# A change to a kernel

A Trainium2 kernel in Tile for eight cores. Each change is traced through the code before it is run; then its result is given, and at the end why.

## The inputs

From the reference program:

~~~python
kernel_name = 'mk_conv_attn_hybrid_d2_conv_nchw512_r2_a7524b'
~~~

The reference program's inputs, by name, type and shape, before any split over the cores:

~~~text
x: bfloat16 [2, 256, 32, 32]
L0_conv_norm_w: bfloat16 [256]
L0_conv_norm_b: bfloat16 [256]
L0_conv_wq: bfloat16 [256, 256]
L0_conv_bq: bfloat16 [256]
L0_conv_wk: bfloat16 [256, 256]
L0_conv_bk: bfloat16 [256]
L0_conv_wv: bfloat16 [256, 256]
L0_conv_bv: bfloat16 [256]
L0_conv_wp: bfloat16 [256, 256]
L0_conv_bp: bfloat16 [256]
L1_attn_Wq: bfloat16 [256, 256]
L1_attn_bq: bfloat16 [256]
L1_attn_Wk: bfloat16 [256, 256]
L1_attn_bk: bfloat16 [256]
L1_attn_Wv: bfloat16 [256, 256]
L1_attn_bv: bfloat16 [256]
L1_attn_Wo: bfloat16 [256, 256]
L1_attn_bo: bfloat16 [256]
L1_ffn_Wg: bfloat16 [256, 8]
L1_ffn_bg: bfloat16 [8]
L1_ffn_W1: bfloat16 [8, 256, 384]
L1_ffn_b1: bfloat16 [8, 384]
L1_ffn_W2: bfloat16 [8, 384, 256]
L1_ffn_b2: bfloat16 [8, 256]
~~~

## The kernel

This version passes the check below.

~~~python
import math
import ml_dtypes
import numpy as np
from concourse import bass, mybir
from concourse.libnrt import PhysicalAddress, get_dma_mask_from_physical, logical_to_physical_core_id
N, C, P = 1024, 256, 128
AF = mybir.ActivationFunctionType
ALU = mybir.AluOpType
AX = mybir.AxisListType
F32, BF, HF = mybir.dt.float32, mybir.dt.bfloat16, mybir.dt.float16
NB = ml_dtypes.bfloat16
GROUPS = [list(range(8))]
def input_shard_spec():
    return {"x": ("core_a", None, None, None)}
def _freqs():
    g = np.arange(256)
    even = 2 * g
    even[0] = 512
    odd = 2 * g + 1
    return [even, odd]
def _tables():
    fr = _freqs()
    t = np.arange(512).reshape(4, P)
    fwd = np.zeros((P, 2, 2, 4, 256))
    for par in range(2):
        ang = 2 * np.pi * ((t[:, :, None] * fr[par][None, None, :]) % N) / N
        fwd[:, par, 0] = np.cos(ang).transpose(1, 0, 2)
        fwd[:, par, 1] = np.sin(ang).transpose(1, 0, 2)
    fwd[:, 0, 1, :, 0] = 0.0
    f = np.stack([fr[j // 2][(j % 2) * P : (j % 2 + 1) * P] for j in range(4)], 1)
    w = np.where(f == 512, 1.0, 2.0) / 32.0
    blk = np.arange(9)
    a = 2 * np.pi * ((f[:, :, None] * blk) % 8) / 8
    ca, sa = np.cos(a) * w[:, :, None], np.sin(a) * w[:, :, None]
    t1 = np.stack([ca, -sa], 1)
    t2 = np.stack([-sa, -ca], 1)
    tw = np.stack([t1, t2], 1)
    tw = np.repeat(tw[:, :, :, :, None, :], 2, axis=4)
    r = np.arange(P)
    ang = 2 * np.pi * ((f[:, :, None] * r) % N) / N
    inv = np.stack([np.cos(ang), np.sin(ang)], 1)
    return fwd, tw, inv
def kernel(tc, ins, outs):
    nc = tc.nc
    out = outs[0]
    V, S, G, T, SY = nc.vector, nc.scalar, nc.gpsimd, nc.tensor, nc.sync
    ET = mybir.EngineType
    fwd_np, tw_np, inv_np = _tables()
    gn_np = np.kron(np.eye(16), np.ones((8, 8)) / 8.0)
    sel_np = np.kron(np.eye(2), np.ones((9, 9)))
    msk_np = np.tile(np.eye(9)[:, 0:8], (2, 1))[:, :, None] * sel_np[:, None, :]
    gn_d = nc.inline_tensor(np.concatenate([gn_np, gn_np / 2], 1).astype(np.float32), name="c_gn")
    tk_d = nc.inline_tensor(np.concatenate([msk_np.reshape(18, 144), np.kron(np.eye(2), np.eye(9)[:, 0:1])], 1).astype(np.float32), name="c_tk")
    ident_d = nc.inline_tensor(np.concatenate([np.eye(P), np.eye(P)[::-1]], 1).astype(np.float16), name="c_ident")
    identb_d = nc.inline_tensor(np.eye(P).astype(NB), name="c_identb")
    fwd_d = nc.inline_tensor(fwd_np.astype(np.float16), name="c_fwd")
    ti_np = np.concatenate([tw_np.reshape(P, -1), inv_np.reshape(P, -1)], 1)
    TW = tw_np.reshape(P, -1).shape[1]
    ti_d = nc.inline_tensor(ti_np.astype(np.float16), name="c_ti")
    wbuf = nc.dram_tensor("wbuf", [8, 18, P], HF)
    cwd = nc.dram_tensor("cwd", [4, 256], HF)
    from contextlib import ExitStack
    with ExitStack() as es:
        sb = es.enter_context(tc.sbuf_pool(name="sb", bufs=1))
        wk = es.enter_context(tc.sbuf_pool(name="wk", bufs=2))
        psT = es.enter_context(tc.psum_pool(name="psT", bufs=2))
        psA = es.enter_context(tc.psum_pool(name="psA", bufs=4))
        psB = es.enter_context(tc.psum_pool(name="psB", bufs=2))
        es.enter_context(tc.manual_schedule(engines={ET.PE, ET.Activation, ET.DVE, ET.SP}))
        _n = [0]
        def tile(shape, dt=HF, name=None):
            _n[0] += 1
            return sb.tile(shape, dt, name=name or f"t{_n[0]}")
        def pa(shape, dt=F32):
            _n[0] += 1
            return psA.tile(shape, dt, name=f"pa{_n[0]}", tag="a")
        def pb(shape, dt=F32):
            _n[0] += 1
            return psB.tile(shape, dt, name=f"pb{_n[0]}", tag="b")
        def mm(o, l, r, st, sp):
            T.matmul(o, l, r, start=st, stop=sp, skip_group_check=True)
        def cp(eng, o, i):
            if eng is S:
                S.copy(o, i)
            else:
                eng.tensor_copy(o, i)
        def collective(dst, src, **kw):
            with tc.collective(replica_groups=GROUPS, shared_outs=[dst], sems=1) as cc:
                (recv,) = cc.sems
                inc = cc.remote_dma_broadcast_einops(dst, src, remote_sem=recv, **kw)
                cc.wait_inc(recv, inc, acquire=[dst])
        nhalf = tile([P, 2], F32, name="nhalf")
        G.memset(nhalf[:], -0.5)
        eps = tile([P, 1], F32, name="eps")
        G.memset(eps[:], 1e-5)
        nident = tile([P, P], name="nident")
        zeros = tile([P, 512], name="zeros")
        V.memset(zeros[:], 0.0)
        vpid = V.partition_id()
        def warm(n, pool=None):
            if n:
                d = (pool or pb)([P, 512])
                for _ in range(n):
                    mm(d[:], zeros[:, 0:P], zeros[:], True, True)
        x_d = ins["x"][0].rearrange("(t p) h w -> p t (h w)", p=P)
        x_sb = tile([P, 2, N], BF, name="x_sb")
        x_loc = tile([P, 2, 256], BF, name="x_loc")
        ident2 = tile([P, 2 * P], name="ident2")
        ident, flip = ident2[:, 0:P], ident2[:, P : 2 * P]
        identb = tile([P, P], BF, name="identb")
        gnt = tile([P, 2 * P], F32, name="gnt")
        rowsA = tile([4, P], BF, name="rowsA")
        rowsC = tile([4, P], BF, name="rowsC")
        rowsB = tile([26, P], BF, name="rowsB")
        dume = tile([P, 1], F32, name="dume")
        xp = lambda t, h: dict(out=x_sb[:, t, h * 512 : h * 512 + 512], in_=x_d[:, t, h * 512 : h * 512 + 512])
        SY.dma_start(**xp(0, 0))
        S.dma_start(**xp(1, 0))
        SY.dma_start(**xp(0, 1))
        SY.dma_start(**xp(1, 1))
        S.activation(dume[:], zeros[:, 0:1], AF.Exp)
        gpid = G.partition_id()
        def rows(dst, names):
            for k, nm in enumerate(names):
                G.dma_start(out=dst[2 * k : 2 * k + 2, :], in_=ins[nm].rearrange("(t p) -> t p", p=P))
        rows(rowsA, ["L0_conv_norm_w", "L0_conv_norm_b"])
        G.dma_start(out=x_loc[:], in_=x_d[:, :, bass.ds((gpid % 4) * 256, 256)])
        rows(rowsC, ["L0_conv_bq", "L0_conv_bv"])
        G.dma_start(out=rowsB[0:2, :], in_=ins["L1_attn_bv"].rearrange("(t p) -> t p", p=P))
        G.dma_start(out=rowsB[2:26, :], in_=ins["L1_ffn_b1"].rearrange("x (t p) -> (x t) p", p=P))
        SY.dma_start(out=identb[:], in_=identb_d[:, :])
        SY.dma_start(out=gnt[:], in_=gn_d[:, :])
        def w2(name, eng):
            t = tile([P, 2, 256], BF, name="w_" + name)
            eng.dma_start(out=t[:], in_=ins[name].rearrange("(t p) c -> p t c", p=P))
            return t
        wk0 = w2("L0_conv_wk", SY)
        wq0 = w2("L0_conv_wq", SY)
        wp0 = w2("L0_conv_wp", SY)
        wv0 = w2("L0_conv_wv", SY)
        SY.dma_start(out=ident2[:], in_=ident_d[:, :])
        bpb = tile([P, 256], BF, name="bpb")
        bob = tile([P, 256], BF, name="bob")
        bgb = tile([P, 8], BF, name="bgb")
        b2_sb = tile([8, 256], BF, name="b2_sb")
        wg = tile([P, 2, 8], BF, name="wg")
        tkt = tile([18, 146], F32, name="tkt")
        SY.dma_start(out=bpb[:], in_=ins["L0_conv_bp"][:].unsqueeze(0).to_broadcast([P, 256]))
        wq1 = w2("L1_attn_Wq", SY)
        wk1 = w2("L1_attn_Wk", SY)
        wv1 = w2("L1_attn_Wv", SY)
        wo1 = w2("L1_attn_Wo", SY)
        SY.dma_start(out=bob[:], in_=ins["L1_attn_bo"][:].unsqueeze(0).to_broadcast([P, 256]))
        fwd = tile([P, 2, 2, 4, 256], name="fwd")
        for par in range(2):
            SY.dma_start(out=fwd[:, par], in_=fwd_d[:, par])
        ti = tile([P, ti_np.shape[1]], name="ti")
        SY.dma_start(out=ti[:], in_=ti_d[:, :])
        SY.dma_start(out=tkt[:], in_=tk_d[:, :])
        SY.dma_start(out=wg[:], in_=ins["L1_ffn_Wg"].rearrange("(t p) x -> p t x", p=P))
        SY.dma_start(out=bgb[:], in_=ins["L1_ffn_bg"][:].unsqueeze(0).to_broadcast([P, 8]))
        SY.dma_start(out=b2_sb[:], in_=ins["L1_ffn_b2"][:, :])
        w1 = [tile([P, 2, 384], BF, name=f"w1_{x}") for x in range(8)]
        w2_ = [tile([P, 3, 256], BF, name=f"w2_{x}") for x in range(8)]
        def stream(xs):
            for x in xs:
                SY.dma_start(out=w1[x][:], in_=ins["L1_ffn_W1"][x].rearrange("(t p) h -> p t h", p=P))
                SY.dma_start(out=w2_[x][:], in_=ins["L1_ffn_W2"][x].rearrange("(t p) e -> p t e", p=P))
        stream(range(2))
        twt = ti[:, 0:TW].rearrange("p (z ri j b k) -> p z ri j b k", z=2, ri=2, j=4, b=2)
        inv = ti[:, TW:].rearrange("p (ri j r) -> p ri j r", ri=2, j=4)
        st6 = tile([P, 3, 6], F32, name="st6")
        mv = tile([P, 2, 2], F32, name="mv")
        av = tile([P, 2], F32, name="av")
        junk = tile([P, 512], name="junk")
        S.activation(junk[:], x_sb[:, 1, 0:512], AF.Identity, scale=1.0 / 512, accum_out=av[:, 0:1])
        S.activation(junk[:], x_sb[:, 1, 0:512], AF.Square, scale=512**-0.5, accum_out=av[:, 1:2])
        V.bn_stats(st6[:, 0, :], x_sb[:, 0, 0:512])
        V.bn_stats(st6[:, 1, :], x_sb[:, 0, 512:])
        V.bn_stats(st6[:, 2, :], x_sb[:, 1, 512:])
        V.bn_aggr(mv[:, 0, :], st6[:, 0:2, :].rearrange("p a b -> p (a b)"))
        V.bn_aggr(mv[:, 1, :], st6[:, 2, :])
        for t in range(2):
            V.scalar_tensor_tensor(mv[:, t, 1:2], mv[:, t, 0:1], mv[:, t, 0:1], mv[:, t, 1:2], ALU.mult, ALU.add)
        def transp(srct, dst_fn, eng):
            for m in range(2):
                tp = pb([P, 256], BF)
                for k in range(2):
                    T.transpose(tp[:, k * P : k * P + P], srct[:, k, m * P : m * P + P], identb[:])
                dst_fn(m, tp, eng)
        warm(8, pa)
        gps = pb([P, 2, 2])
        mm(gps[:, 1, :], gnt[:, P : 2 * P], av[:], True, False)
        for t in range(2):
            mm(gps[:, t, :], gnt[:, t * P : t * P + P], mv[:, t, :], False, t == 1)
        gm2 = tile([P, 2], F32, name="gm2")
        gvar = tile([P, 2], F32, name="gvar")
        gmn = tile([P, 2], F32, name="gmn")
        V.tensor_copy(gmn[:], gps[:, :, 0])
        V.tensor_tensor(gm2[:], gmn[:], gmn[:], ALU.mult)
        V.scalar_tensor_tensor(gvar[:], gps[:, :, 1], 1e-6, gm2[:], ALU.add, ALU.subtract)
        grs = tile([P, 2], F32, name="grs")
        G.tensor_tensor(grs[:], gvar[:], nhalf[:], ALU.pow)
        colp = pb([P, 4], BF)
        T.transpose(colp[:], rowsA[:], identb[0:4, 0:4])
        cols = tile([P, 4], F32, name="cols")
        S.copy(cols[:], colp[:])
        nmw = tile([P, 2], F32, name="nmw")
        V.scalar_tensor_tensor(nmw[:], gmn[:], -1.0, cols[:, 0:2], ALU.mult, ALU.mult)
        warm(1, pa)
        atp = pa([P, 2, 256])
        for m in range(2):
            for k in range(2):
                mm(atp[:, m, :], wk0[:, k, m * P : m * P + P], wq0[:, k, :], k == 0, k == 1)
        at = tile([P, 2, 256], name="at")
        S.activation(at[:], atp[:], AF.Copy, scale=1.0 / 16)
        wpT = tile([P, 2, 256], name="wpT")
        transp(wp0, lambda m, tp, e: cp(e, wpT[:, m, :], tp[:]), S)
        warm(2, pa)
        colpC = pb([P, 4], BF)
        T.transpose(colpC[:], rowsC[:], identb[0:4, 0:4])
        colsb = tile([P, 4], BF, name="colsb")
        S.copy(colsb[:], colpC[:])
        dp = pb([P, 2])
        for m in range(2):
            for k in range(2):
                mm(dp[:, m : m + 1], wk0[:, k, m * P : m * P + P], colsb[:, k : k + 1], k == 0, k == 1)
        dcol = tile([P, 2], name="dcol")
        S.activation(dcol[:], dp[:], AF.Copy, scale=1.0 / 16)
        pvp = pa([P, 2, 256])
        for m in range(2):
            for k in range(2):
                mm(pvp[:, m, :], wv0[:, k, m * P : m * P + P], wpT[:, k, :], k == 0, k == 1)
        pvT = tile([P, 2, 256], name="pvT")
        vrb = tile([P, 256], name="vrb")
        S.activation(nident[:], ident, AF.Copy, scale=-1.0 / 256)
        ga = tile([P, 2], F32, name="ga")
        gb = tile([P, 2], F32, name="gb")
        V.tensor_tensor(ga[:], grs[:], cols[:, 0:2], ALU.mult)
        for t in range(2):
            V.scalar_tensor_tensor(gb[:, t : t + 1], nmw[:, t : t + 1], grs[:, t : t + 1], cols[:, 2 + t : 3 + t], ALU.mult, ALU.add)
        h_sb = tile([P, 2, N], name="h_sb")
        h_loc = tile([P, 2, 256], name="h_loc")
        def norm(dst, srct, t):
            V.tensor_scalar(dst, srct, ga[:, t : t + 1], gb[:, t : t + 1], ALU.mult, ALU.add)
        for t in range(2):
            norm(h_loc[:, t, :], x_loc[:, t, :], t)
        for t in range(2):
            norm(h_sb[:, t, 0:256], x_sb[:, t, 0:256], t)
        for t in range(2):
            G.tensor_scalar(h_sb[:, t, 512:1024], x_sb[:, t, 512:1024], ga[:, t : t + 1], gb[:, t : t + 1], ALU.mult, ALU.add)
        gp = [pa([P, 256]) for _ in range(2)]
        for k in range(2):
            for m in range(2):
                mm(gp[m][:], at[:, k, m * P : m * P + P], h_loc[:, k, :], k == 0, k == 1)
        crp = pb([P, 256])
        for k in range(2):
            mm(crp[:], dcol[:, k : k + 1].to_broadcast([P, P]), h_loc[:, k, :], k == 0, k == 1)
        g_sb = tile([P, 2, 256], name="g_sb")
        crb = tile([P, 256], name="crb")
        S.copy(g_sb[:, 0, :], gp[0][:])
        V.tensor_copy(g_sb[:, 1, :], gp[1][:])
        S.copy(crb[:], crp[:])
        S.copy(pvT[:], pvp[:])
        vrp = pb([P, 256])
        for k in range(2):
            mm(vrp[:], colsb[:, 2 + k : 3 + k].to_broadcast([P, P]), wpT[:, k, :], k == 0, k == 1)
        S.copy(vrb[:], vrp[:])
        for t in range(2):
            norm(h_sb[:, t, 256:512], x_sb[:, t, 256:512], t)
        st = tile([P, 2, 8], F32, name="st")
        e_sb = tile([P, 8, 256], name="e_sb")
        vp_sb = tile([P, 8, 256], name="vp_sb")
        def smm(o, its):
            for u, it in enumerate(its):
                for k in range(2):
                    mm(o[:, u, :], h_sb[:, k, it * P : it * P + P], g_sb[:, k, :], k == 0 and u == 0, False)
            mm(o[:], ident, crb[:].unsqueeze(1).to_broadcast([P, len(its), 256]), False, True)
            V.tensor_reduce(st[:, 0, its[0] : its[-1] + 1], o[:], AX.X, ALU.max, negate=True)
            for u, it in enumerate(its):
                S.activation(e_sb[:, it, :], o[:, u, :], AF.Exp, bias=st[:, 0, it : it + 1], accum_out=st[:, 1, it : it + 1])
        for it in range(8):
            smm(pa([P, 1, 256]), [it])
        colpB = pb([P, 26], BF)
        T.transpose(colpB[:], rowsB[:], identb[0:26, 0:26])
        b1c = tile([P, 24], F32, name="b1c")
        bvc = tile([P, 2], BF, name="bvc")
        str_ = tile([P, 8, 16], F32, name="str_")
        collective(str_[:], st[:].rearrange("p a b -> p (a b)"), repeat="R p f -> S p R f")
        for i2 in range(4):
            vp = pa([P, 2, 256])
            for u in range(2):
                it = i2 * 2 + u
                for k in range(2):
                    mm(vp[:, u, :], h_sb[:, k, it * P : it * P + P], pvT[:, k, :], k == 0 and u == 0, False)
            mm(vp[:], ident, vrb[:].unsqueeze(1).to_broadcast([P, 2, 256]), False, True)
            if i2 < 3:
                cp(V if i2 < 2 else S, vp_sb[:, i2 * 2 : i2 * 2 + 2, :], vp[:])
        tps = [psT.tile([P, 256], F32, name=f"tps{t}", tag="t") for t in range(2)]
        for t in range(2):
            mm(tps[t][:], identb[:], bpb[:], True, False)
            for k in range(2):
                mm(tps[t][:, k * P : k * P + P], x_loc[:, k, t * P : t * P + P], identb[:], False, False)
        V.tensor_copy(bvc[:], colpB[:, 0:2])
        V.tensor_copy(b1c[:], colpB[:, 2:26])
        own = str_[:, bass.ds((vpid // 4) * 4, 4), :]
        nm = tile([P, 8], F32, name="nm")
        V.tensor_reduce(nm[:], own[:, :, 0:8].rearrange("p r k -> p k r"), AX.X, ALU.min)
        dl = tile([P, 4, 8], F32, name="dl")
        V.tensor_tensor(dl[:, 0:4, :], nm[:].unsqueeze(1).to_broadcast([P, 4, 8]), own[:, :, 0:8], ALU.subtract)
        ex = tile([P, 4, 8], F32, name="ex")
        S.activation(ex[:], dl[:], AF.Exp)
        V.tensor_copy(w1[2][0:1, 0, 0:1], str_[0:1, 0, 0:1])
        stream(range(2, 6))
        V.tensor_tensor(dl[:, 0:4, :], ex[:, 0:4, :], own[:, :, 8:16], ALU.mult)
        den = tile([P, 8], F32, name="den")
        V.tensor_reduce(den[:], dl[:, 0:4, :].rearrange("p r k -> p k r"), AX.X, ALU.add)
        V.reciprocal(den[:], den[:])
        exo = ex[:, bass.ds(vpid % 4, 1), :].rearrange("p a b -> p (a b)")
        fs = tile([P, 8], F32, name="fs")
        vf = tile([P, 8, 256], name="vf")
        wqk = tile([P, 2, 8, 64], name="wqk")
        wvT = tile([P, 2, 256], name="wvT")
        woT = tile([P, 2, 256], name="woT")
        jobs = []
        for z, w in enumerate([wq1, wk1, wv1, wo1]):
            for m in range(2):
                if z < 2:
                    jobs.append((w, m, wqk[:, m, :, z * 32 : z * 32 + 32], 1))
                else:
                    jobs.append((w, m, (wvT, woT)[z - 2][:, m, :], 0))
        def wjob(eng=S):
            w, m, dst, heads = jobs.pop(0)
            tp = pb([P, 256], BF)
            for k in range(2):
                T.transpose(tp[:, k * P : k * P + P], w[:, k, m * P : m * P + P], identb[:])
            cp(eng, dst, tp[:].rearrange("p (h d) -> p h d", h=8) if heads else tp[:])
        wjob()
        wjob()
        for it in range(6):
            if it < 2:
                own_f = ex[:, bass.ds(vpid % 4, 1), it : it + 1].rearrange("p a b -> p (a b)")
                V.tensor_scalar(vf[:, it, :], vp_sb[:, it, :], den[:, it : it + 1], own_f, ALU.mult, ALU.mult)
            else:
                V.tensor_scalar(vf[:, it, :], vp_sb[:, it, :], fs[:, it : it + 1], None, ALU.mult)
            if it == 0:
                V.tensor_tensor(fs[:], den[:], exo, ALU.mult)
        for it in range(6, 8):
            S.activation(vf[:, it, :], vp[:, it - 6, :], AF.Copy, scale=fs[:, it : it + 1])
        wjob()
        wjob()
        snd = tile([P, 2, 8, 64], name="snd")
        sndv = tile([P, 2, 8, 32], name="sndv")
        lnT1 = tile([P, 2, 256], name="lnT1")
        def scaled(eng, o, i, rs):
            if eng is S:
                S.activation(o, i, AF.Copy, scale=rs)
            else:
                V.tensor_scalar(o, i, rs, None, ALU.mult)
        lns, qks = [], []
        t16 = tile([P, 2, 256], name="t16")
        sm = tile([P, 2], name="sm")
        def tmm(t, it):
            mm(tps[t][:], e_sb[:, it, t * P : t * P + P], vf[:, it, :], False, it == 7)
        def qk(t):
            qp = pa([P, 8, 64])
            for k in range(2):
                mm(qp[:].rearrange("p a b -> p (a b)"), lnT1[:, k, t * P : t * P + P], wqk[:, k].rearrange("p a b -> p (a b)"), k == 0, k == 1)
            qks.append(qp)
        def ln1(t):
            with nc.allow_low_precision(reason="the sum is rounded once, as the matmul operand"):
                S.activation(t16[:, t, :], tps[t][:], AF.Copy, accum_out=sm[:, t : t + 1])
            s6 = tile([P, 6], F32)
            m2 = tile([P, 2], F32)
            ve = tile([P, 1], F32)
            rs = tile([P, 1], F32)
            V.bn_stats(s6[:], tps[t][:])
            V.bn_aggr(m2[:], s6[:])
            V.tensor_scalar(ve[:], m2[:, 1:2], 1e-5, None, ALU.add)
            G.tensor_tensor(rs[:], ve[:], nhalf[:, 0:1], ALU.pow)
            lns.append((None, rs[:]))
        def ctr(t):
            tp = pb([P, 2, P])
            for k in range(2):
                mm(tp[:, k, :], t16[:, t, k * P : k * P + P], ident, k == 0, False)
            for k in range(2):
                mm(tp[:, k, :], sm[:, t : t + 1].to_broadcast([P, P]), nident[:], False, k == 1)
            return tp
        for it in range(4):
            for t in range(2):
                tmm(t, it)
        for t in range(2):
            for it in range(4, 8):
                tmm(t, it)
        ln1(0)
        tp = ctr(0)
        ln1(1)
        S.copy(lnT1[:, :, 0:P], tp[:])
        tp = ctr(1)
        S.copy(lnT1[:, :, P : 2 * P], tp[:])
        qk(0)
        qk(1)
        scaled(S, snd[:, 0], qks[0][:], lns[0][1])
        scaled(V, snd[:, 1, 0:4], qks[1][:, 0:4], lns[1][1])
        scaled(S, snd[:, 1, 4:8], qks[1][:, 4:8], lns[1][1])
        wjob(V)
        wjob(V)
        vps = pa([P, 2, 256])
        for t in range(2):
            for k in range(2):
                mm(vps[:, t, :], lnT1[:, k, t * P : t * P + P], wvT[:, k, :], k == 0 and t == 0, k == 1)
        wjob()
        wjob()
        allr = [tile([P, 8, 256], BF, name=f"allr{c}") for c in range(2)]
        rcv = tile([P, 8, 2, 64], name="rcv")
        collective(rcv[:], snd[:], rearrange="R p t S f -> S p R t f")
        rq = rcv[:].rearrange("p (b k) t f -> p b (k t) f", b=2)
        for t in range(2):
            scaled((V, S)[t], sndv[:, t].rearrange("p h d -> p (h d)"), vps[:, t, :], lns[t][1])
        rcvv = tile([P, 8, 2, 32], name="rcvv")
        collective(rcvv[:], sndv[:], rearrange="R p t S f -> S p R t f")
        rv = rcvv[:].rearrange("p (b k) t f -> p (b k t) f", b=2)
        warm(5, pa)
        u = tile([P, 2, 4, 2, 64], name="u")
        G.tensor_copy(w1[6][0:1, 0, 0:1], rcv[0:1, 0, 0, 0:1])
        stream(range(6, 8))
        for par, op in enumerate([ALU.add, ALU.subtract]):
            V.tensor_tensor(u[:, par].rearrange("p k b f -> p b k f"), rq[:, :, 0:4, :], rq[:, :, 4:8, :], op)
        fq = tile([P, 2, 8, 2, 32], name="fq")
        pr = tile([P, 2, 8, 2, 32], name="pr")
        z = tile([P, 2, 8], F32, name="z")
        lt = tile([P, 2, 2, 8, 9], name="lt")
        cps = pb([18, P])
        for par in range(2):
            for ri in range(2):
                fp = pa([P, 2, P])
                for hf in range(2):
                    for k in range(4):
                        mm(fp[:, hf, :], fwd[:, par, ri, k, hf * P : hf * P + P], u[:, par, k].rearrange("p b f -> p (b f)"), k == 0, k == 3)
                S.activation(
                    fq[:, ri, par * 4 : par * 4 + 4].rearrange("p j q d -> p (j q d)"),
                    fp[:].rearrange("p h f -> p (h f)"),
                    AF.Copy,
                    scale=1.0 / 32,
                )
        cx0 = tile([P, 3, 4, 32], name="cx0")
        j0, j1 = slice(0, 4), slice(4, 8)
        def pr0(js):
            V.tensor_tensor(pr[:, 0, js].rearrange("p j r d -> p r j d"), fq[:, :, js, 0, :], fq[:, :, js, 1, :], ALU.mult)
        def lts(E, par, js):
            for q in range(2):
                E.tensor_tensor(
                    lt[:, q, :, js],
                    twt[:, q, :, par * 2 : par * 2 + 2].rearrange("p ri j b k -> p ri (j b) k"),
                    z[:, q, js].unsqueeze(1).unsqueeze(3).to_broadcast([P, 2, 4, 9]),
                    ALU.mult,
                )
        G.tensor_tensor(cx0[:, 0], fq[:, 0, j0, 0, :], fq[:, 1, j0, 1, :], ALU.mult)
        G.tensor_tensor(cx0[:, 1], fq[:, 1, j0, 0, :], fq[:, 0, j0, 1, :], ALU.mult)
        G.tensor_tensor(cx0[:, 2], cx0[:, 0], cx0[:, 1], ALU.subtract)
        pr0(j0)
        V.tensor_reduce(z[:, 0, j0], pr[:, 0, j0].rearrange("p j r d -> p j (r d)"), AX.X, ALU.add)
        V.tensor_tensor(pr[:, 1, j1, 0, :], fq[:, 0, j1, 0, :], fq[:, 1, j1, 1, :], ALU.mult)
        pr0(j1)
        V.tensor_reduce(z[:, 1, j0], cx0[:, 2], AX.X, ALU.add)
        lts(G, 0, j0)
        V.scalar_tensor_tensor(pr[:, 1, j1, 1, :], fq[:, 1, j1, 0, :], -1.0, fq[:, 0, j1, 1, :], ALU.mult, ALU.mult)
        V.tensor_reduce(z[:, :, j1], pr[:, :, j1].rearrange("p z j r d -> p z j (r d)"), AX.X, ALU.add)
        lts(V, 1, j1)
        v2 = tile([P, 2, 16, 32], name="v2")
        vfp = pa([P, 2, 8, 32])
        mm(vfp[:].rearrange("p b m d -> p (b m d)"), flip, rv.rearrange("p m d -> p (m d)"), True, True)
        for d in range(2):
            S.copy(v2[:, :, d * 8 : d * 8 + 8, :], vfp[:])
        warm(6, pa)
        n = 0
        for par in range(2):
            for q in range(2):
                for j in range(par * 2, par * 2 + 2):
                    for ri in range(2):
                        mm(cps[:], lt[:, q, ri, 2 * j : 2 * j + 2, :].rearrange("p b k -> p (b k)"), inv[:, ri, j, :], n == 0, n == 15)
                        n += 1
        cand = tile([18, 16], F32, name="cand")
        co2 = tile([18, P], F32, name="co2")
        cbp = pb([18, 8, 16])
        def spread(h):
            for blk in range(8):
                mm(cbp[:, blk, h * 8 : h * 8 + 8], tkt[:, blk * 18 : blk * 18 + 18], cand[:, h * 8 : h * 8 + 8], True, True)
        V.max(cand[:, 0:8], cps[:])
        V.match_replace(co2[:], cand[:, 0:8], cps[:], -3.0e38)
        warm(1, pa)
        spread(0)
        V.max(cand[:, 8:16], co2[:])
        spread(1)
        cbf = cbp[:].rearrange("p a b -> p (a b)")
        top = tile([18, 16], F32, name="top")
        co3 = tile([18, P], F32, name="co3")
        V.max(top[:, 0:8], cbf)
        V.match_replace(co3[:], top[:, 0:8], cbf, -3.0e38)
        ntop = tile([18, 1], F32, name="ntop")
        V.tensor_scalar(ntop[:], top[:, 0:1], -1.0, None, ALU.mult)
        V.max(top[:, 8:16], co3[:])
        e13 = tile([18, 13], F32, name="e13")
        zs = tile([18, 1], F32, name="zs")
        ec = tile([18, P], F32, name="ec")
        S.activation(ec[:], cps[:], AF.Exp, bias=ntop[:])
        S.activation(e13[:], top[:, 0:13], AF.Exp, bias=ntop[:], accum_out=zs[:])
        wr = tile([18, P], name="wr")
        V.scalar_tensor_tensor(wr[:], cps[:], top[:, 12:13], ec[:], ALU.is_ge, ALU.mult)
        V.reciprocal(zs[:], zs[:])
        orp = pb([P, 256])
        mm(orp[:], identb[:], bob[:], True, False)
        for k in range(2):
            mm(orp[:], bvc[:, k : k + 1].to_broadcast([P, P]), woT[:, k, :], False, k == 1)
        orb = tile([P, 256], name="orb")
        S.copy(orb[:], orp[:])
        for t in range(2):
            mm(tps[t][:], ident, orb[:], False, False)
        rzp = pb([P, 2])
        T.matmul(rzp[:], zs[:].to_broadcast([18, P]), tkt[:, 144:146], start=True, stop=True)
        rz = tile([P, 2], F32, name="rz")
        V.tensor_copy(rz[:], rzp[:])
        warm(6, pa)
        tz = tile([P, 2, N], name="tz")
        with tc.collective(replica_groups=GROUPS, shared_outs=[wbuf[:, :, :], tz[:, 0, :], tz[:, 1, :]], sems=3) as cc:
            inc = cc.remote_dma_broadcast_einops(wbuf[:, :, :], wr[:], remote_sem=cc.sems[0], repeat="R p f -> S R p f")
            cc.wait_inc(cc.sems[0], inc, acquire=[wbuf[:, :, :]])
            for arm in tc.SwitchCoreId([ET.Pool], n=256):
                me = arm.logical % 8
                mask = get_dma_mask_from_physical(arm.pa.phys, arm.pa.phys)
                for b in range(2):
                    win = bass.AP(wbuf[:, :, :].tensor, (me * 18 + b * 9) * 128 + 1, [[1, P], [1, N]])
                    cc.remote_dma(tz[:, b, :], win, remote_sem=cc.sems[1 + b], pid=arm.pa.pnc, routing_id=arm.pa.rid, dma_engine_mask=mask)
            n_eng = bin(mask).count("1")
            for b in range(2):
                cc.wait_inc(cc.sems[1 + b], n_eng, acquire=[tz[:, b, :]])
        snd2 = tile([P, 8, 2, 32], name="snd2")
        for b in range(2):
            ctp = pa([P, 8, 32])
            for d in range(8):
                mm(
                    ctp[:].rearrange("p m d -> p (m d)"),
                    tz[:, b, d * P : d * P + P],
                    v2[:, b, 7 - d : 15 - d, :].rearrange("p m d -> p (m d)"),
                    d == 0,
                    d == 7,
                )
            scaled((S, V)[b], snd2[:, b * 4 : b * 4 + 4].rearrange("p s t d -> p (s t d)"), ctp[:].rearrange("p m d -> p (m d)"), rz[:, b : b + 1])
        rc2 = tile([P, 2, 8, 32], name="rc2")
        collective(rc2[:], snd2[:], rearrange="R p S t f -> S p t R f")
        dumg = tile([P, 1], F32, name="dumg")
        S.activation(dumg[:], zeros[:, 0:1], AF.Sqrt)
        warm(6)
        cxT = tile([P, 2, 256], name="cxT")
        tpx = []
        for t in range(2):
            tp = pb([P, 2, P], HF)
            cx = rc2[:, t].rearrange("p h d -> p (h d)")
            for k in range(2):
                T.transpose(tp[:, k, :], cx[:, k * P : k * P + P], ident)
            cp((V, S)[t], cxT[:, :, t * P : t * P + P], tp[:])
        for t in range(2):
            for k in range(2):
                mm(tps[t][:], cxT[:, k, t * P : t * P + P], woT[:, k, :], False, k == 1)
        lnT2 = tile([P, 2, 256], name="lnT2")
        t1 = tile([P, 2, 256], name="t1")
        m2 = tile([P, 2, 2], F32, name="m2")
        ve = tile([P, 2], F32, name="ve")
        rs = tile([P, 2], name="rs")
        nmean = tile([P, 2], name="nmean")
        s6s = []
        for t in range(2):
            s6 = tile([P, 6], F32)
            V.bn_stats(s6[:], tps[t][:])
            S.copy(t1[:, t, :], tps[t][:])
            s6s.append(s6)
        for t in range(2):
            V.bn_aggr(m2[:, t, :], s6s[t][:])
        S.activation(ve[:], m2[:, :, 1], AF.Sqrt, bias=eps[:])
        V.tensor_scalar(nmean[:], m2[:, :, 0], -1.0, None, ALU.mult)
        with nc.allow_low_precision(reason="rounded once, as the matmul operand"):
            V.reciprocal(rs[:], ve[:])
        ops = [psT.tile([P, 256], F32, name=f"ops{c}", tag="t") for c in range(2)]
        tc2 = tile([P, 2, 256], name="tc2")
        for t in range(2):
            tp = pb([P, 2, P])
            for k in range(2):
                mm(tp[:, k, :], t1[:, t, k * P : k * P + P], ident, k == 0, False)
            for k in range(2):
                mm(tp[:, k, :], nmean[:, t : t + 1].to_broadcast([P, P]), ident, False, k == 1)
            cp(S, tc2[:, :, t * P : t * P + P], tp[:])
        S.activation(dumg[:], zeros[:, 0:1], AF.Gelu)
        rsp = pa([P, 2, P])
        for t in range(2):
            mm(rsp[:, t, :], rs[:, t : t + 1].to_broadcast([P, P]), ident, t == 0, True)
        for t in range(2):
            V.tensor_tensor(
                lnT2[:, :, t * P : t * P + P],
                tc2[:, :, t * P : t * P + P],
                rsp[:, t, :].unsqueeze(1).to_broadcast([P, 2, P]),
                ALU.mult,
            )
        for c in range(2):
            mm(ops[c][:], ident, zeros[:, 0:256], True, False)
            for t in range(2):
                mm(ops[c][:, t * P : t * P + P], t1[:, t, c * P : c * P + P], ident, False, False)
        gl = {}
        gs = {}
        def up(i2):
            hp = pa([P, 2, 256])
            for v in range(2):
                x, m = divmod(i2 * 2 + v, 3)
                for k in range(2):
                    mm(hp[:, v, :], w1[x][:, k, m * P : m * P + P], lnT2[:, k, :], k == 0, k == 1)
            for v in range(2):
                x, m = divmod(i2 * 2 + v, 3)
                if m == 0:
                    gl[x] = wk.tile([P, 3, 256], HF, name="gl", tag=f"gl{x % 2}")
                S.activation(gl[x][:, m, :], hp[:, v, :], AF.Gelu, bias=b1c[:, i2 * 2 + v : i2 * 2 + v + 1])
        def gate(x):
            gs[x] = tile([P, 3, 256], name=f"gs{x}")
            V.tensor_tensor(gs[x][:], gl[x][:], cwb[:, x, :].unsqueeze(1).to_broadcast([P, 3, 256]), ALU.mult)
        cw = tile([P, 2, 8], name="cw")
        scp = pb([P, 2, 8])
        mm(scp[:], identb[:], bgb[:].unsqueeze(1).to_broadcast([P, 2, 8]), True, False)
        for t in range(2):
            for k in range(2):
                mm(scp[:, t, :], lnT2[:, k, t * P : t * P + P], wg[:, k, :], False, k == 1)
        m8 = tile([P, 2, 8], F32, name="m8")
        mb = tile([P, 2], F32, name="mb")
        th = tile([P, 2, 8], F32, name="th")
        for t in range(2):
            V.max(m8[:, t, :], scp[:, t, :])
        for t in range(2):
            V.tensor_scalar(mb[:, t : t + 1], m8[:, t, 0:1], m8[:, t, 1:2], -0.5, ALU.add, ALU.mult)
        for t in range(2):
            S.activation(th[:, t, :], scp[:, t, :], AF.Tanh, bias=mb[:, t : t + 1])
        V.tensor_scalar(th[:], th[:], 0.5, 0.5, ALU.mult, ALU.add)
        for t in range(2):
            V.scalar_tensor_tensor(cw[:, t, :], scp[:, t, :], m8[:, t, 1:2], th[:, t, :], ALU.is_ge, ALU.mult)
        cwb = tile([P, 8, 256], name="cwb")
        def cwmm(x2):
            cp_ = pb([P, 2, 256])
            for uu in range(2):
                x = x2 * 2 + uu
                for t in range(2):
                    mm(cp_[:, uu, t * P : t * P + P], cw[:, t, x : x + 1].to_broadcast([P, P]), ident, True, True)
            V.tensor_copy(cwb[:, x2 * 2 : x2 * 2 + 2, :], cp_[:])
        cwT = tile([8, 256], name="cwT")
        def down(c, x):
            for k in range(3):
                mm(ops[c][:], w2_[x][:, k, c * P : c * P + P], gs[x][:, k, :], False, x == 7 and k == 2)
        def base(c):
            mm(ops[c][:], b2_sb[:, c * P : c * P + P], cwT[:], False, False)
        for i2 in range(3):
            up(i2)
        ctp2 = pb([8, 256], HF)
        for t in range(2):
            T.transpose(ctp2[:, t * P : t * P + P], cw[:, t, :], ident)
        V.tensor_copy(cwT[:], ctp2[:])
        SY.dma_start(out=cwd[:, :], in_=cwT[4:8, :])
        SY.dma_start(out=cwb[:, 4:8, :], in_=cwd[:, :].unsqueeze(0).to_broadcast([P, 4, 256]))
        up(3)
        for x in range(2):
            cp_ = pb([P, 256])
            for t in range(2):
                mm(cp_[:, t * P : t * P + P], cw[:, t, x : x + 1].to_broadcast([P, P]), ident, t == 0, True)
            V.tensor_copy(cwb[:, x, :], cp_[:])
            gate(x) if x == 0 else None
        up(4)
        gate(1)
        up(5)
        down(0, 0)
        cwmm(1)
        up(6)
        gate(2)
        base(0)
        base(1)
        down(0, 1)
        up(7)
        gate(3)
        down(0, 2)
        up(8)
        gate(4)
        down(0, 3)
        up(9)
        gate(5)
        down(0, 4)
        up(10)
        gate(6)
        down(1, 0)
        up(11)
        gate(7)
        down(0, 5)
        down(1, 1)
        down(0, 6)
        down(1, 2)
        down(0, 7)
        fin = tile([P, 2, 256], BF, name="fin")
        of = out.rearrange("b (c p) h w -> p b c (h w)", p=P)
        chip = lambda arm, r: PhysicalAddress.from_phys(
            logical_to_physical_core_id(arm.logical - arm.logical % 8 + r, arm.node_id_4), node_id=arm.node_id_4
        )
        with tc.collective(replica_groups=GROUPS, shared_outs=[a[:] for a in allr], sems=2) as cc:
            def finish(c):
                S.copy(fin[:, c, :], ops[c][:])
                for arm in tc.SwitchCoreId([ET.Pool, ET.SP], n=256):
                    me, dst = arm.logical % 8, chip(arm, 0)
                    mask = get_dma_mask_from_physical(arm.pa.phys, dst.phys)
                    cc.remote_dma(allr[c][:, me, :], fin[:, c, :], remote_sem=cc.sems[c], pid=dst.pnc, routing_id=dst.rid, dma_engine_mask=mask)
                    if me == 0:
                        total = sum(bin(get_dma_mask_from_physical(chip(arm, r).phys, dst.phys)).count("1") for r in range(8))
                        cc.wait_inc(cc.sems[c], total, acquire=[allr[c][:]])
                        for b in range(2):
                            SY.dma_start(
                                out=of[:, b, c, :].rearrange("p (q n) -> p q n", q=4),
                                in_=allr[c][:, b * 4 : b * 4 + 4, :],
                            )
            finish(0)
            for x in range(3, 8):
                down(1, x)
            finish(1)
~~~

## The check

Each version is built for the chip and then run in the instruction-level simulator with its race detector on. The run must end, and the outputs must be finite and agree with the reference within bounds. A version can fail by a data race, a semaphore race, a deadlock, NaN or inf, wrong values, a read of memory that it has not written, or a refusal by the build. The simulator fills memory that was never written with NaN and refuses most reads of bytes that still belong to an earlier tile. Tile gives a tile its slot at its first write; tiles of one tag take their slots in the order in which the code first writes them, while other ready work may be reordered; a deadlock over slots is found when the kernel is built. The race detector takes semaphore waits and drains, with what follows from them, as order. Queue order serves between TensorE's matmuls and transposes, except in the row-tile case below; on another engine it does not order a compute instruction's write after an earlier compute instruction's read, whatever the distance. It also counts as data races, when nothing orders them, two engines on one PSUM bank and 32-partition quadrant, reads included; two matmuls from different row tiles of one tiling mode into one bank and quadrant; and two Pool instructions in which different Q7 cores both read or both write the same 16 partitions, the cores being counted from each operand's start partition. A wait on an engine's compute instruction covers its earlier compute instructions. Most reads of SBUF or PSUM bytes last written under another tensor's name are refused, padding included.

## Change 1, to the kernel above

~~~diff
--- before.py
+++ after.py
@@ -126,8 +126,6 @@
         rows(rowsA, ["L0_conv_norm_w", "L0_conv_norm_b"])
         G.dma_start(out=x_loc[:], in_=x_d[:, :, bass.ds((gpid % 4) * 256, 256)])
         rows(rowsC, ["L0_conv_bq", "L0_conv_bv"])
-        G.dma_start(out=rowsB[0:2, :], in_=ins["L1_attn_bv"].rearrange("(t p) -> t p", p=P))
-        G.dma_start(out=rowsB[2:26, :], in_=ins["L1_ffn_b1"].rearrange("x (t p) -> (x t) p", p=P))
         SY.dma_start(out=identb[:], in_=identb_d[:, :])
         SY.dma_start(out=gnt[:], in_=gn_d[:, :])
         def w2(name, eng):
@@ -201,6 +199,8 @@
         V.scalar_tensor_tensor(gvar[:], gps[:, :, 1], 1e-6, gm2[:], ALU.add, ALU.subtract)
         grs = tile([P, 2], F32, name="grs")
         G.tensor_tensor(grs[:], gvar[:], nhalf[:], ALU.pow)
+        G.dma_start(out=rowsB[0:2, :], in_=ins["L1_attn_bv"].rearrange("(t p) -> t p", p=P))
+        G.dma_start(out=rowsB[2:26, :], in_=ins["L1_ffn_b1"].rearrange("x (t p) -> (x t) p", p=P))
         colp = pb([P, 4], BF)
         T.transpose(colp[:], rowsA[:], identb[0:4, 0:4])
         cols = tile([P, 4], F32, name="cols")
@@ -216,7 +216,7 @@
         S.activation(at[:], atp[:], AF.Copy, scale=1.0 / 16)
         wpT = tile([P, 2, 256], name="wpT")
         transp(wp0, lambda m, tp, e: cp(e, wpT[:, m, :], tp[:]), S)
-        warm(2, pa)
+        warm(3, pa)
         colpC = pb([P, 4], BF)
         T.transpose(colpC[:], rowsC[:], identb[0:4, 0:4])
         colsb = tile([P, 4], BF, name="colsb")
@@ -227,10 +227,6 @@
                 mm(dp[:, m : m + 1], wk0[:, k, m * P : m * P + P], colsb[:, k : k + 1], k == 0, k == 1)
         dcol = tile([P, 2], name="dcol")
         S.activation(dcol[:], dp[:], AF.Copy, scale=1.0 / 16)
-        pvp = pa([P, 2, 256])
-        for m in range(2):
-            for k in range(2):
-                mm(pvp[:, m, :], wv0[:, k, m * P : m * P + P], wpT[:, k, :], k == 0, k == 1)
         pvT = tile([P, 2, 256], name="pvT")
         vrb = tile([P, 256], name="vrb")
         S.activation(nident[:], ident, AF.Copy, scale=-1.0 / 256)
@@ -261,6 +257,10 @@
         S.copy(g_sb[:, 0, :], gp[0][:])
         V.tensor_copy(g_sb[:, 1, :], gp[1][:])
         S.copy(crb[:], crp[:])
+        pvp = pa([P, 2, 256])
+        for m in range(2):
+            for k in range(2):
+                mm(pvp[:, m, :], wv0[:, k, m * P : m * P + P], wpT[:, k, :], k == 0, k == 1)
         S.copy(pvT[:], pvp[:])
         vrp = pb([P, 256])
         for k in range(2):
@@ -295,14 +295,12 @@
                     mm(vp[:, u, :], h_sb[:, k, it * P : it * P + P], pvT[:, k, :], k == 0 and u == 0, False)
             mm(vp[:], ident, vrb[:].unsqueeze(1).to_broadcast([P, 2, 256]), False, True)
             if i2 < 3:
-                cp(V if i2 < 2 else S, vp_sb[:, i2 * 2 : i2 * 2 + 2, :], vp[:])
+                cp(V if i2 < 1 else S, vp_sb[:, i2 * 2 : i2 * 2 + 2, :], vp[:])
         tps = [psT.tile([P, 256], F32, name=f"tps{t}", tag="t") for t in range(2)]
         for t in range(2):
             mm(tps[t][:], identb[:], bpb[:], True, False)
             for k in range(2):
                 mm(tps[t][:, k * P : k * P + P], x_loc[:, k, t * P : t * P + P], identb[:], False, False)
-        V.tensor_copy(bvc[:], colpB[:, 0:2])
-        V.tensor_copy(b1c[:], colpB[:, 2:26])
         own = str_[:, bass.ds((vpid // 4) * 4, 4), :]
         nm = tile([P, 8], F32, name="nm")
         V.tensor_reduce(nm[:], own[:, :, 0:8].rearrange("p r k -> p k r"), AX.X, ALU.min)
@@ -335,8 +333,6 @@
             for k in range(2):
                 T.transpose(tp[:, k * P : k * P + P], w[:, k, m * P : m * P + P], identb[:])
             cp(eng, dst, tp[:].rearrange("p (h d) -> p h d", h=8) if heads else tp[:])
-        wjob()
-        wjob()
         for it in range(6):
             if it < 2:
                 own_f = ex[:, bass.ds(vpid % 4, 1), it : it + 1].rearrange("p a b -> p (a b)")
@@ -347,8 +343,6 @@
                 V.tensor_tensor(fs[:], den[:], exo, ALU.mult)
         for it in range(6, 8):
             S.activation(vf[:, it, :], vp[:, it - 6, :], AF.Copy, scale=fs[:, it : it + 1])
-        wjob()
-        wjob()
         snd = tile([P, 2, 8, 64], name="snd")
         sndv = tile([P, 2, 8, 32], name="sndv")
         lnT1 = tile([P, 2, 256], name="lnT1")
@@ -389,9 +383,14 @@
         for it in range(4):
             for t in range(2):
                 tmm(t, it)
+            if it >= 2:
+                wjob(V)
         for t in range(2):
             for it in range(4, 8):
                 tmm(t, it)
+            wjob(V)
+        V.tensor_copy(bvc[:], colpB[:, 0:2])
+        V.tensor_copy(b1c[:], colpB[:, 2:26])
         ln1(0)
         tp = ctr(0)
         ln1(1)
@@ -472,7 +471,7 @@
         mm(vfp[:].rearrange("p b m d -> p (b m d)"), flip, rv.rearrange("p m d -> p (m d)"), True, True)
         for d in range(2):
             S.copy(v2[:, :, d * 8 : d * 8 + 8, :], vfp[:])
-        warm(6, pa)
+        warm(5, pa)
         n = 0
         for par in range(2):
             for q in range(2):
@@ -520,7 +519,7 @@
         T.matmul(rzp[:], zs[:].to_broadcast([18, P]), tkt[:, 144:146], start=True, stop=True)
         rz = tile([P, 2], F32, name="rz")
         V.tensor_copy(rz[:], rzp[:])
-        warm(6, pa)
+        warm(5, pa)
         tz = tile([P, 2, N], name="tz")
         with tc.collective(replica_groups=GROUPS, shared_outs=[wbuf[:, :, :], tz[:, 0, :], tz[:, 1, :]], sems=3) as cc:
             inc = cc.remote_dma_broadcast_einops(wbuf[:, :, :], wr[:], remote_sem=cc.sems[0], repeat="R p f -> S R p f")
@@ -667,56 +666,63 @@
                 mm(cp_[:, t * P : t * P + P], cw[:, t, x : x + 1].to_broadcast([P, P]), ident, t == 0, True)
             V.tensor_copy(cwb[:, x, :], cp_[:])
             gate(x) if x == 0 else None
+        gate(1)
         up(4)
-        gate(1)
+        cwmm(1)
         up(5)
+        gate(2)
         down(0, 0)
-        cwmm(1)
         up(6)
-        gate(2)
         base(0)
         base(1)
+        gate(3)
+        up(7)
         down(0, 1)
-        up(7)
-        gate(3)
-        down(0, 2)
         up(8)
         gate(4)
-        down(0, 3)
+        down(0, 2)
         up(9)
         gate(5)
+        up(10)
+        down(0, 3)
+        up(11)
+        gate(6)
         down(0, 4)
-        up(10)
-        gate(6)
+        gate(7)
         down(1, 0)
-        up(11)
-        gate(7)
         down(0, 5)
         down(1, 1)
+        down(1, 2)
         down(0, 6)
-        down(1, 2)
+        down(1, 3)
+        down(1, 4)
         down(0, 7)
         fin = tile([P, 2, 256], BF, name="fin")
         of = out.rearrange("b (c p) h w -> p b c (h w)", p=P)
         chip = lambda arm, r: PhysicalAddress.from_phys(
             logical_to_physical_core_id(arm.logical - arm.logical % 8 + r, arm.node_id_4), node_id=arm.node_id_4
         )
-        with tc.collective(replica_groups=GROUPS, shared_outs=[a[:] for a in allr], sems=2) as cc:
+        with tc.collective(replica_groups=GROUPS, shared_outs=[a[:] for a in allr], sems=3) as cc:
             def finish(c):
                 S.copy(fin[:, c, :], ops[c][:])
                 for arm in tc.SwitchCoreId([ET.Pool, ET.SP], n=256):
                     me, dst = arm.logical % 8, chip(arm, 0)
                     mask = get_dma_mask_from_physical(arm.pa.phys, dst.phys)
-                    cc.remote_dma(allr[c][:, me, :], fin[:, c, :], remote_sem=cc.sems[c], pid=dst.pnc, routing_id=dst.rid, dma_engine_mask=mask)
+                    parts = [(0, P)] if c == 0 else [(0, 64), (64, P)]
+                    for i, (lo, hi) in enumerate(parts):
+                        cc.remote_dma(
+                            allr[c][lo:hi, me, :], fin[lo:hi, c, :], remote_sem=cc.sems[c + i], pid=dst.pnc, routing_id=dst.rid, dma_engine_mask=mask
+                        )
                     if me == 0:
                         total = sum(bin(get_dma_mask_from_physical(chip(arm, r).phys, dst.phys)).count("1") for r in range(8))
-                        cc.wait_inc(cc.sems[c], total, acquire=[allr[c][:]])
-                        for b in range(2):
-                            SY.dma_start(
-                                out=of[:, b, c, :].rearrange("p (q n) -> p q n", q=4),
-                                in_=allr[c][:, b * 4 : b * 4 + 4, :],
-                            )
+                        for i, (lo, hi) in enumerate(parts):
+                            cc.wait_inc(cc.sems[c + i], total, acquire=[allr[c][lo:hi]])
+                            for b in range(2):
+                                SY.dma_start(
+                                    out=of[lo:hi, b, c, :].rearrange("p (q n) -> p q n", q=4),
+                                    in_=allr[c][lo:hi, b * 4 : b * 4 + 4, :],
+                                )
             finish(0)
-            for x in range(3, 8):
+            for x in range(5, 8):
                 down(1, x)
             finish(1)
~~~

### Trace

1. The hunks, in the diff's order:
- The two `rowsB` DMAs move on the Pool queue to after `G.tensor_tensor(grs[:], ...)`.
- `warm(2, pa)` becomes `warm(3, pa)`.
- `pvp` (tag "a") moves after `crb`.
- `vp_sb` for i2=1 is copied by ScalarE instead of VectorE.
- The reads of `colpB` (tag "b") into `bvc` and `b1c` move behind the new `wjob(V)` calls.
- Four `wjob()` calls are removed. Two `wjob(V)` appear at it=2,3, and two after the t passes.
- Two `warm(6, pa)` become 5.
- The `up/gate/down` order changes: tags gl0/gl1, "a", "b", `ops`.
- `finish` gains a third semaphore and splits c=1 into partitions 0–63 and 64–127.

2. `rowsB`. The writers cover rows 0:2 and 2:26, and the reader is `T.transpose(colpB[:], rowsB[:], identb[0:26, 0:26])`. It still stands after both writers, under the same name, with all 26 rows covered. Tile derives the wait from that. Closed.

3. `warm` counts. Each call allocates one tag "a" tile and writes it n times with start=True; nobody reads it. `zeros` is set by VectorE earlier. The number of tiles is unchanged. Closed.

4. `pvp`. Could its move leave `pvT` late or block a slot? PE now does gp0, gp1, crp, pvp, then vrp. `pvp` reads `wv0` and `wpT`, and ScalarE filled the latter much earlier. ScalarE's order is `g_sb` half 0, `crb`, then `S.copy(pvT[:], pvp[:])`. Tag "a" has four slots: gp0, gp1 and pvp are three live tiles, while `atp` and the warm tile are finished. Up to `pvp`, PE needs no ScalarE work that stands behind `pvT`. The first reader of `pvT` is the vp loop. Closed.

5. `cp(V if i2 < 1 else S, ...)`. i2=0 goes to VectorE, i2=1 and 2 to ScalarE, and i2=3 stays in PSUM as `vp` for `vf` 6 and 7. ScalarE's earlier items are the eight exponentials of smm, whose tiles PE finished before vp. Each vp tile owns a bank, so two engines do not meet in one bank. `vf` it=2,3 on VectorE reads `vp_sb` slices 2,3 with a tracked wait. No ScalarE item before that copy waits on VectorE's vf. Closed.

6. The job list. `jobs` holds 8: 0–3 are wqk, 4–5 `wvT`, 6–7 `woT`. The new calls are it=2 (job 0), it=3 (1), t=0 (2), t=1 (3), then the unchanged `wjob(V)` twice (4, 5) and `wjob()` twice (6, 7). That makes 8 pops. `qk(0)` follows job 3, `vps` follows job 5, and `woT` is first read much later. Closed.

7. Tag "b" with `colpB` held. There are two slots. Does job 1's transpose wait for `colpB`, while `V.tensor_copy(bvc[:], colpB[:, 0:2])` stands behind job 1's own copy on VectorE? With `colpB` resident, job 0 takes the slot that `vrp` left (`S.copy(vrb...)` is done). Job 1 needs a slot at its first write. If slots were handed out in strict rotation, the next one would be `colpB`'s, and PE and VectorE would wait on each other. Tile allocates slots from a free pool as tiles are released, at the first write. Job 0's tile has one reader, its VectorE copy, which stands before job 1's copy; after it that slot is free and job 1 takes it. Jobs 2 and 3 do the same.

8. Engine order for step 7. VectorE does vf 0–5, then copies 0–3, then bvc and b1c. PE does tmm it 0–2, job 0, tmm 3, job 1, tmm(0,4..7), job 2, tmm(1,4..7), job 3. Job 0's copy needs only PE's tmm it 0–2 before it, which need vf 0–2. tmm 4 and 5 need vf 4 and 5, ahead of all copies on VectorE. tmm 6 and 7 need ScalarE's vf, which needs `fs`, formed at it=0. There is no cycle with one circulating slot. `ctr(0)` and `ctr(1)` come after both reads of `colpB`, so two slots serve them.

9. `bvc` and `b1c`. Their first readers are `mm(orp[:], bvc...)` and the Gelu bias, both later. Closed.

10. Gates. gl[x] is complete at up(1), up(2), up(4), up(5), up(7), up(8), up(10), up(11) for x=0..7. The new code puts gate 1 after up(3), gate 2 after up(5), gate 3 after up(6), gate 4 after up(8), gate 5 after up(9), gates 6 and 7 after up(11). All follow completion. `cwb` slice 1 is written in the loop before `gate(1)`; slices 2,3 by `cwmm(1)` before `gate(2)`; slices 4–7 by the DMA through `cwd`.

11. gl slots. Each tag has two. gl[4] is first written at up(6) and needs gate 0; gl[5] at up(7) needs gate 1; gl[6] at up(9) needs gate 2; gl[7] at up(10) needs gate 3. Each stands earlier in the code, so no gate waits behind a later Gelu.

12. Downs. c=0 runs 0..7 once each, every one after its gate: down(0,3) after gate 3, down(0,4) after gate 4, down(0,7) last. c=1 runs 0..4 before `finish(0)` and 5..7 after it. No term is missed or doubled. The two `ops` tiles have separate banks, so `S.copy(fin[:, 0, :], ops[0][:])` does not collide with down(1,5).

13. `finish`. For c=0, parts=[(0,128)] with sems[0]. For c=1, parts 0–63 use sems[1] and 64–127 use sems[2]. Could early increments of one half fill the other's wait? The Trainium skill's DMA page warns of exactly this when DMAs share a semaphore; here each half has its own. Each half is one `remote_dma` per core with the same mask, so the expected total per semaphore is the same `total`. 64 rows divide over up to 16 engines.

14. Does each output DMA read only what its wait acquired? It reads `allr[c][lo:hi, b*4:b*4+4, :]`, for c=1 of shape [64, 4, 256], and writes `of[lo:hi, ...]` viewed as the same shape. The acquire is `allr[c][lo:hi]`, the same rows. The shared output stays the whole `a[:]`, so the acquire is now a part of it. No printed line demands equality; this remains a small builder risk.

15. The riskiest accesses are the held `colpB` with one circulating tag "b" slot, closed by job 0's VectorE copy preceding job 1's, and the partial acquire, closed by one semaphore per half. No certain fault was found. The forecast is that the version passes, with slot deadlock the chief remaining doubt.

Verdict before the run: it passes the check (chance of passing: 77 in 100).

### Result

The version passed the check.

## Why change 1 passed

A near version read memory that it had not written, or went out of bounds:

~~~text
concourse.bass_interp.WorkerFailure: Worker process crashed during simulation: 1 (exit code 1), 2 (exit code 1), 3 (exit code 1), 4 (exit code 1), 5 (exit code 1), 6 (exit code 1), 7 (exit code 1), 8 (exit code 1)
Worker 1 raised RuntimeError: Attempt to read data for sbuf tensor cwb_1345 (id: 141) accessed memory that's uninitialized
(The other workers' errors are in this exception's `raised`, and on stderr.)
~~~

From that version to this one:

~~~diff
--- before.py
+++ after.py
@@ -669,8 +669,8 @@
         gate(1)
         up(4)
+        cwmm(1)
         up(5)
         gate(2)
         down(0, 0)
-        cwmm(1)
         up(6)
         base(0)
~~~

The near version broke in the reordered tail, where each `gate(x)` multiplies `gl[x]` by `cwb[:, x, :]` and the writers of `cwb` are spread over three places. The loop over `x in range(2)` writes slices 0 and 1. The DMA from `cwd` writes 4 to 7. Only `cwmm(1)` writes slices 2 and 3, through `cwb[:, x2 * 2 : x2 * 2 + 2, :]` with x2 = 1.

The version keeps `cwmm(1)` after `up(4)`, ahead of `gate(2)`, so Tile sees the read follow the write and orders it. The kernel before the change also had `cwmm(1)` ahead of `gate(2)`.

The near version issued `gate(2)` first and `cwmm(1)` after `down(0, 0)`. Its message names the SBUF tensor `cwb` as uninitialized; the reader is `gate(2)` on slice 2, since only the gates read `cwb`, slices 0, 1 and 4 to 7 had writers ahead of their gates, `gate(3)` stands behind `cwmm(1)` in both versions, and the differing lines only move `cwmm(1)`. A read that precedes the write in the traced code gets no wait on it. The deciding rule follows from the code together with the message: the bytes must be written by an earlier line.

On a chip. No chip run of this version is shown, and a pass in the simulator leaves that open.

The trace in hindsight. Step 10 decided it, with "slices 2,3 by `cwmm(1)` before `gate(2)`". That is the line the near version breaks. Recounted: completion of `gl` at `up(1)`, `up(2)`, `up(4)`, `up(5)`, `up(7)`, `up(8)`, `up(10)`, `up(11)`; eight `wjob` pops; eight downs per `c`. Step 15 ranked the held `colpB` and the partial acquire as riskiest instead of this one. The pass settles both for the build and simulator: the partial `acquire=[allr[c][lo:hi]]` is accepted, and no slot deadlock arises on tag "b", where step 7 rested on slots coming from a free pool.

To carry over. When calls that fill slices of one tile are interleaved with calls that read single slices, list for each read the call that writes that very slice and check that it stands earlier in the code.
